# A change to a kernel

A Trainium2 kernel in raw Bass. Each change is traced through the code before it is run; then its result is given, and at the end why.

## The reference

~~~python
import numpy as np
import jax
import jax.numpy as jnp
def _softmax(x, axis=-1):
    return jax.nn.softmax(x, axis=axis)
def _gelu(x):
    return jax.nn.gelu(x, approximate=True)
def _silu(x):
    return jax.nn.silu(x)
def _sigmoid(x):
    return jax.nn.sigmoid(x)
def _layernorm(x, axis=-1, eps=1e-05):
    m = jnp.mean(x, axis=axis, keepdims=True)
    v = jnp.var(x, axis=axis, keepdims=True)
    return (x - m) / jnp.sqrt(v + eps)
def _scatter_add(tgt, idx, src, axis=0):
    return tgt.at[idx].add(src)
def _segment_sum(src, seg, n):
    return jax.ops.segment_sum(src, seg, n)
kernel_name = 'mk_adj_preln_d2_adj_r2_67c38e'
def setup_inputs(seed: int=0):
    np.random.seed(seed)
    _w = jnp.asarray
    def _rec_inputs():
        import jax
        import jax.numpy as jnp
        _gk = jax.random.key(seed)
        x = -0.006082 + 1.001 * jax.random.normal(jax.random.fold_in(_gk, 1), (8192, 64), jnp.float32)
        _w = (1.0 + jnp.arange(8192, dtype=jnp.float32)) ** (-0.5)
        _w = _w / _w.mean()
        _pij = jnp.clip(0.000244141 * _w[:, None] * _w[None, :], 0.0, 1.0)
        _a = jax.random.uniform(jax.random.fold_in(_gk, 2), (8192, 8192)) < _pij
        adj = _a.astype(jnp.int32)
        return (x, adj)
    x, adj = _rec_inputs()
    def _L0_gnn_setup():
        import jax, jax.numpy as jnp
        import numpy as np
        ALPHA = 0.2
        NEG_INF = -9000000000000000.0
        key = jax.random.key(seed)
        k1, k2, k3, k4 = jax.random.split(key, 4)
        N, F_IN, F_OUT = (512, 64, 64)
        h = jax.random.normal(k1, (N, F_IN), dtype=jnp.float32)
        adj = jax.random.randint(k2, (N, N), 0, 2, dtype=jnp.int32)
        lim_W = 1.414 * np.sqrt(6.0 / (F_IN + F_OUT))
        W = jax.random.uniform(k3, (F_IN, F_OUT), minval=-lim_W, maxval=lim_W, dtype=jnp.float32)
        lim_a = 1.414 * np.sqrt(6.0 / (2 * F_OUT + 1))
        a = jax.random.uniform(k4, (2 * F_OUT, 1), minval=-lim_a, maxval=lim_a, dtype=jnp.float32)
        return {'h': h, 'adj': adj, 'W': W, 'a': a}
    _L0_gnn_all = _L0_gnn_setup()
    _L0_gnn_in = {k: v for k, v in _L0_gnn_all.items() if k in ('W', 'a')}
    del _L0_gnn_all
    def _L1_gnn_setup():
        import jax, jax.numpy as jnp
        import numpy as np
        ALPHA = 0.2
        MASK_VAL = -9000000000000000.0
        key = jax.random.key(seed)
        k1, k2, k3 = jax.random.split(key, 3)
        N, D = (4096, 64)
        h = jax.random.normal(k1, (N, D), dtype=jnp.float32)
        adj = jax.random.randint(k2, (N, N), 0, 2, dtype=jnp.int32)
        a = jax.random.normal(k3, (2 * D, 1), dtype=jnp.float32) * (1.414 / np.sqrt(D))
        return {'h': h, 'adj': adj, 'a': a}
    _L1_gnn_all = _L1_gnn_setup()
    _L1_gnn_in = {k: v for k, v in _L1_gnn_all.items() if k in ('a',)}
    del _L1_gnn_all
    return {'x': x, 'adj': adj, 'L0_gnn_W': _L0_gnn_in['W'], 'L0_gnn_a': _L0_gnn_in['a'], 'L1_gnn_a': _L1_gnn_in['a']}
def reference(x, adj, L0_gnn_W, L0_gnn_a, L1_gnn_a):
    import jax
    import jax.numpy as jnp
    def _L0_gnn_ref(h, adj, W, a):
        import jax, jax.numpy as jnp
        import numpy as np
        ALPHA = 0.2
        NEG_INF = -9000000000000000.0
        F_OUT = W.shape[1]
        Wh = h @ W
        a1, a2 = (a[:F_OUT, 0], a[F_OUT:, 0])
        e = (Wh @ a1)[:, None] + (Wh @ a2)[None, :]
        e = jax.nn.leaky_relu(e, negative_slope=ALPHA)
        scores = jnp.where(adj > 0, e, jnp.float32(NEG_INF))
        attention = jax.nn.softmax(scores, axis=1)
        h_prime = attention @ Wh
        return jax.nn.elu(h_prime)
    def _L1_gnn_ref(h, adj, a):
        import jax, jax.numpy as jnp
        import numpy as np
        ALPHA = 0.2
        MASK_VAL = -9000000000000000.0
        D = h.shape[1]
        wh1 = h @ a[:D, :]
        wh2 = h @ a[D:, :]
        e = wh1 + wh2.T
        e = jnp.where(e > 0, e, ALPHA * e)
        scores = jnp.where(adj > 0, e, MASK_VAL)
        attention = jax.nn.softmax(scores, axis=1)
        h_prime = attention @ h
        return jax.nn.relu(h_prime)
    h = jnp.maximum(_layernorm(x, axis=-1), 0.0)
    x = x + _L0_gnn_ref(h, adj, L0_gnn_W, L0_gnn_a)
    h = jnp.maximum(_layernorm(x, axis=-1), 0.0)
    x = x + _L1_gnn_ref(h, adj, L1_gnn_a)
    return x
_drawn_inputs = setup_inputs
def setup_inputs(seed=0):
    import zlib
    import numpy as np
    out = dict(_drawn_inputs(seed))
    spreads = {}
    factors = {}
    for name, (base, spread) in spreads.items():
        noise = np.random.default_rng([zlib.crc32(name.encode()), seed]).standard_normal(out[name].shape)
        drawn = base * np.exp(spread * noise) if base else spread * noise
        out[name] = jnp.asarray(drawn.astype(out[name].dtype))
    for name, factor in factors.items():
        out[name] = (out[name] * factor).astype(out[name].dtype)
    return out
~~~

## The kernel

This version passes the check below. Parts that the changes do not touch are left out, as marked.

~~~python
import concourse.bass as bass
from concourse import mybir
from contextlib import ExitStack
F32 = mybir.dt.float32
F16 = mybir.dt.float16
I32 = mybir.dt.int32
U32 = mybir.dt.uint32
I16 = mybir.dt.int16
ALU = mybir.AluOpType
ACT = mybir.ActivationFunctionType
AX = mybir.AxisListType
P = 128
ALPHA = 0.2
EPS = 1e-5
MASKED = -9.0e15
# ... lines 16 to 20 left out
SEG = 4
RING = 4
HEAD_UNITS = [
# ... lines 24 to 27 left out
HEAD = len(HEAD_UNITS)
# ... lines 29 to 38 left out
    out, at = [], 0
# ... lines 40 to 46 left out
def take_steps(t):
    rounds, units, levels = word_rounds_of(t), len(units_of(t)), levels_of(t)
# ... lines 49 to 52 left out
class Tile:
    def __init__(self, t, i=0):
        def so_far(of, tiles=None, per_turn=RING):
            return sum(of(k) for k in (range(t) if tiles is None else tiles)) + i * (per_turn * of(t))
        self.static, self.t = t, i * RING + t
        self.par, self.ring = t % 2, t % RING
        self.pair = i * (RING // 2) + t // 2
        self.units, self.chunks, self.groups = units_of(t), chunks_of(t), groups_of(t)
        self.segments, self.levels = segments_of(t), levels_of(t)
        self.slots = 8 * sum(r for r, _ in self.units)
        self.chunk = so_far(chunks_of)
        self.unit = so_far(lambda k: len(units_of(k)))
        self.segment = so_far(lambda k: len(segments_of(k)))
        self.group = so_far(groups_of)
        self.group_static = sum(groups_of(k) for k in range(t))
        self.ring_chunks = so_far(chunks_of, range(t % RING, t, RING), 1)
        self.take_step = so_far(take_steps)
        self.score_step = so_far(score_steps)
    def groups_until(self, back):
        return self.group - sum(groups_of(k) for k in range(self.static - back + 1, self.static))
class Window:
    def __init__(self, s, i, tiles):
        self.s, self.i, self.tiles = s, i, tiles
    def back(self, k):
        return Tile(self.s - k, self.i) if 0 <= self.s - k < self.tiles else None
def each_step(eng, tiles, lag, step, start=0):
    first = -(-(HEAD + lag) // RING) * RING
# ... lines 80 to 86 left out
def gat_kernel(nc, x_d, adj_d, w_d, a0_d, a1_d, out_d):
    N, D = x_d.shape
# ... lines 89 to 93 left out
    NU = sum(len(units_of(t)) for t in range(NT))
# ... lines 95 to 110 left out
    with ctx:
        def sb(name, shape, dt=F32):
            return ctx.enter_context(nc.sbuf_tensor(name, shape, dt))
        def sem(name):
            return ctx.enter_context(nc.semaphore(name))
        def by_tile(ap, width=D):
            return ap.rearrange("p (t d) -> p t d", d=width)
# ... lines 118 to 120 left out
        table3 = by_tile(table[:, :], R)
        x_all = sb("x_all", [P, SZ])
        x3 = by_tile(x_all[:, :])
        agg = sb("agg", [P, SZ])
        agg3 = by_tile(agg[:, :])
        big_scores = agg[:, SZ - C0 * P:SZ]
        identity = sb("identity", [P, P])
        weights = sb("weights", [P, BITS * P], F16)
        before = sb("before", [P, P])
        mean_of = sb("mean_of", [P, P])
        word_no = sb("word_no", [P, WORDS])
        edge_no = sb("edge_no", [P, KMAX + EMAX], I16)
        select = sb("select", [SEG, SEG * P])
        room = sb("room", [P, NU])
        eps = sb("eps", [P, 1])
        keys = sb("keys", [P, WORDS])
# ... lines 137 to 150 left out
        total = sb("total", [P, 1])
        place = sb("place", [P, KMAX + EMAX], F16)
        edge_f = sb("edge_f", [P, C0])
# ... lines 154 to 165 stand in the diff
        slope = sb("slope", [P, SEG * P])
        mask = sb("mask", [P, SEG * P])
        leaky = sb("leaky", [P, SEG * P])
# ... lines 169 to 171 left out
        den = sb("den", [P, RING])
        no_edge = sb("no_edge", [P, 2])
        rec = sb("rec", [P, 2])
        acc = sb("acc", [P, RING * D])
        acc3 = by_tile(acc[:, :])
# ... lines 177 to 180 left out
        pair_a, pair_b = sb("pair_a", [P, 2 * D]), sb("pair_b", [P, 2 * D])
        pair_s = sb("pair_s", [P, 4])
        root2 = sb("root2", [P, 2])
        stats = sb("stats", [P, 2 * 6])
        aggr = sb("aggr", [P, 4])
# ... lines 186 to 205 left out
        consts, dve_c = sem("consts_made"), sem("dve_const_step")
# ... lines 207 to 213 left out
        gates = sem("gate")
# ... lines 215 to 217 left out
        pool_1, pool_2, pool_3 = sem("pool_sum_step"), sem("pool_x_step"), sem("pool_h_step")
# ... lines 219 to 221 left out
        pool_m = sem("reach_made")
        class Table:
            def __init__(self, n):
                def s(name):
                    return sem(f"{name}_t{n}")
                self.n, self.layer = n, {0: 0, 2: 0, 3: 1}[n]
                self.step, self.act, self.var, self.root, self.h = (
                    s("dve_step"), s("act_step"), s("var_made"), s("root_made"), s("h_made"))
                self.wT_ps, self.wT, self.wa_ps, self.wa = s("wT_ps"), s("wT"), s("wa_ps"), s("wa")
                self.hT_ps, self.hT, self.rows_ps, self.rows = s("hT_ps"), s("hT"), s("rows_ps"), s("rows")
                self.mean_ps, self.mean, self.stored = s("mean_ps"), s("mean"), s("stored")
        class Attention:
            def __init__(self, n):
                def s(name):
                    self.signals.append(sem(f"{name}_{n}"))
                    return self.signals[-1]
                self.n, self.signals = n, []
                self.index_copied, self.rows_in = s("index_copied"), [s(f"rows_in{r}") for r in range(RING)]
                self.s2T_turned, self.s2T_made, self.s2_spread = s("s2T_turned"), s("s2T_made"), s("s2_spread")
                self.slope_made, self.distance_made, self.s2_read = (
                    s("slope_made"), s("distance_made"), s("s2_read"))
                self.masked, self.dve, self.shifted, self.probs = (
                    s("masked"), s("dve_score_step"), s("shifted"), s("probs_made"))
                self.turned, self.turned_copied, self.group_summed = (
                    s("turned"), s("turned_copied"), s("group_summed"))
                self.copied = s("sums_copied")
        class Dense:
            def __init__(self, n, spare=None):
                def s(name):
                    return spare.signals.pop() if spare else sem(f"dense_{name}_{n}")
                self.n = n
                self.s2, self.adj, self.dve, self.shifted, self.probs = (
                    s("s2"), s("adj_in"), s("dve_step"), s("shifted"), s("probs"))
                self.turned, self.copied, self.summed, self.done = s("turned"), s("copied"), s("summed"), s("done")
                self.post, self.neg, self.exp, self.x_in, self.x_out = s("post"), s("neg"), s("exp"), s("x_in"), s("x_out")
        first_table, dense_tables = Table(0), [Table(2), Table(3)]
        layers = [Attention(0), Attention(1)]
# ... lines 259 to 271 stand in the diff
        def gate(eng):
            eng.sem_inc(gates, 1)
        def col(ap, at, n=1):
            return ap[:, bass.ds(at, n)]
        def tiles_of(ap3, t, n=1):
            return ap3[:, bass.ds(t, n), :]
# ... lines 278 to 283 left out
        def rows_dma(eng, to_dram, ap_d, ap3, s):
            for part, view in ((slice(0, HEAD), head_of(ap_d)), (slice(HEAD, NT), tail_of(ap_d))):
                a, b = (view, ap3[:, part, :]) if to_dram else (ap3[:, part, :], view)
                eng.dma_start(a, b).then_inc(s, 16)
# ... lines 288 to 292 left out
        def _(sp):
            def load_tile(w):
                cur = w.back(0)
                if cur:
                    if cur.static >= 2:
                        sp.wait_ge(casts, cur.t * 2 - 2)
                    src = adj_head[w.s] if w.s < HEAD else adj_tail[w.i * RING + (w.s - HEAD)]
                    sp.dma_start(adj[cur.par][:, :], src).then_inc(adj_in[cur.par], 16)
                done = w.back(12)
                if done and w.s % 2 == 0:
                    sp.wait_ge(row_made, done.pair + 1)
# ... lines 304 to 339 left out
            with sp.If(dense < 1):
                def store(w):
                    done = w.back(3)
                    if done and w.s % RING == RING - 1:
                        sp.wait_ge(out_pairs, done.pair + 2)
# ... lines 345 to 347 left out
                        else:
                            dst = tail_of(out_d)[:, bass.ds(w.i * RING + (done.static - HEAD), RING), :]
                        sp.dma_start(dst, src).then_inc(out_in, 16)
                each_step(sp, NT, 3, store)
                sp.wait_ge(out_in, NT // RING * 16)
            with sp.If(dense > 0):
                rows_dma(sp, False, x_d, x3, x_again)
                for L, B in zip(dense_layers, dense_tables):
                    dense_loads(L, B)
                    sp.wait_ge(L.post, 1)
                    if L.n == 0:
                        rows_dma(sp, False, x_d, by_tile(x_b), L.x_in)
# ... lines 360 to 368 left out
        def _(pool):
            G = nc.gpsimd
            def make_consts():
                G.memset(identity[:, :], 0.0).then_inc(consts, 1)
                G.memset(before[:, :], 1.0).then_inc(consts, 1)
                pool.wait_ge(consts, 2)
                G.affine_select(out=identity[:, :], in_=identity[:, :], compare_op=ALU.not_equal, fill=1.0,
                                base=0, pattern=[[-1, P]], channel_multiplier=1).then_inc(consts, 1)
                G.affine_select(out=before[:, :], in_=before[:, :], compare_op=ALU.is_gt, fill=0.0,
                                base=0, pattern=[[1, P]], channel_multiplier=-1).then_inc(consts, 1)
                G.iota(word_no[:, :], [[1, WORDS]], base=-OFFSET, channel_multiplier=0,
                       allow_small_or_imprecise_dtypes=True).then_inc(consts, 1)
# ... lines 381 to 386 stand in the diff
                G.tensor_copy(index[cur.ring][:, 0:cur.chunks], col(index_all, cur.chunk, cur.chunks)
                              ).then_inc(L.index_copied, 1)
                pool.wait_ge(L.index_copied, cur.t + 1)
                gate(pool)
                for c in range(cur.chunks):
                    G.indirect_dma_start(
                        rows[cur.ring][:, c * RG:(c + 1) * RG], None, table_d[L.n],
# ... lines 394 to 416 stand in the diff
                                mean_row[0][:, :].unsqueeze(1).to_broadcast(wide), ALU.mult
                                ).then_inc(pool_1, 1)
                c.n = 2
                c.wait()
# ... lines 421 to 447 stand in the diff
            def step(w):
                if w.back(1):
                    reach_of(w.back(1))
# ... lines 451 to 468 left out
            with pool.If(dense < 1):
                pool.wait_ge(pair_out, NT // 2 * 16)
                each_step(pool, NT, RING, step2)
        @block.scalar
        def _(act):
            A = nc.scalar
            def roots(B, k, n):
                at = slice(k * (NT // n), (k + 1) * (NT // n))
                act.wait_ge(B.var, k + 1)
                A.activation(stat[:, NT:2 * NT][:, at], stat[:, 0:NT][:, at], ACT.Ln, bias=eps[:, :]
# ... lines 479 to 487 left out
            def make_table(B, quads):
                for q in quads:
# ... lines 490 to 495 left out
                    if B.layer == 0:
                        A.copy(table3[:, four, :], by_tile(rows_ps[q % 2][:, 0:4 * R], R)).then_inc(B.rows, 1)
                    else:
                        A.copy(table3[:, four, D:R], by_tile(rows_ps[q % 2][:, 0:8], 2)).then_inc(B.rows, 1)
            def mean(B):
                act.wait_ge(B.mean_ps, 1)
                A.copy(mean_row[B.layer][:, :], sum_ps[:, 0:D]).then_inc(B.mean, 1)
            def cast(cur, h):
                if h == 0:
                    act.wait_ge(adj_in[cur.par], cur.pair * 16 + 16)
# ... lines 506 to 509 left out
                gate(act)
                A.activation(signs[h][:, :], adj[cur.par][:, h * HALF:(h + 1) * HALF], ACT.Sign,
                             accum_out=degree[cur.par][:, h:h + 1]).then_inc(casts, 1)
            def probs(L, t):
                act.wait_ge(L.shifted, t.t + 1)
                if t.static >= RING:
                    if L.n == 0:
                        act.wait_ge(recs, t.pair - 1)
                    else:
                        act.wait_ge(out_pairs, t.pair - 1)
                gate(act)
                sc = scores_of(t)
                A.activation(sc, sc, ACT.Exp, bias=shift[t.par][:, :],
                             accum_out=den[:, t.ring:t.ring + 1]).then_inc(L.probs, 1)
            def copy_s2(L, t, k):
                n = t.segments[k][3]
                act.wait_ge(L.s2T_turned, t.segment + (k + 1))
                A.copy(s2T[0:n, :], s2T_ps[0:n, 0:P]).then_inc(L.s2T_made, 1)
            def slopes(L, t, k):
                u, c0, e0, n = t.segments[k]
                g, w = t.segment + k, n * P
                if t.static or k:
                    act.wait_ge(L.masked, g)
                act.wait_ge(L.s2_spread, g + 1)
                gate(act)
# ... lines 535 to 541 stand in the diff
                    n = len(chunks) * P
                    act.wait_ge(L.turned, t.group + (k + 1))
                    if t.group_static + k >= 2:
                        act.wait_ge(L.group_summed, t.group + k - 1)
                    gate(act)
                    A.copy(buffer[:, 0:n], turned_ps[:, 0:n]).then_inc(L.turned_copied, 1)
            def step(w):
                L = layers[0]
                cur, t3, t4 = w.back(0), w.back(3), w.back(4)
                if t4:
                    probs(L, t4)
                if cur and w.s:
                    cast(cur, 0)
                if t3:
                    copy_s2(L, t3, 0)
# ... lines 557 to 563 stand in the diff
                        copy_s2(L, t3, k)
                        slopes(L, t3, k)
                if t4:
                    copy_turned(L, t4)
                if w.s % 2 == 0 and w.back(6):
                    a = w.back(6)
                    act.wait_ge(neg_made, a.pair + 1)
                    A.activation(pair_b[:, :], pair_b[:, :], ACT.Exp).then_inc(exp_made, 1)
                if w.s % 2 and w.back(7):
                    a = w.back(7)
                    act.wait_ge(var_made, a.pair + 1)
                    if a.static >= 2:
                        act.wait_ge(pool_3, a.pair * 9)
                    gate(act)
                    A.activation(root2[:, :], aggr[:, :].rearrange("p (t v) -> p t v", v=2)[:, :, 1],
                                 ACT.Ln, bias=eps[:, :]).then_inc(act_r, 1)
                    act.wait_ge(act_r, a.pair + 1)
                    A.activation(root2[:, :], root2[:, :], ACT.Exp, scale=-0.5).then_inc(root_made, 1)
            def step2(w):
                L = layers[1]
                cur, t1 = w.back(0), w.back(1)
                if cur:
                    copy_s2(L, cur, 0)
                if t1:
                    probs(L, t1)
                if cur:
                    slopes(L, cur, 0)
                    for k in range(1, len(cur.segments)):
                        copy_s2(L, cur, k)
                        slopes(L, cur, k)
                if t1:
                    copy_turned(L, t1)
            def dense_attend(L):
                with act.Fori(0, NT) as i:
                    act.wait_ge(L.shifted, i + 1)
                    gate(act)
                    A.activation(dense_scores, dense_scores, ACT.Exp, bias=shift[0][:, :],
                                 accum_out=den[:, 0:1]).then_inc(L.probs, 1)
# ... lines 602 to 608 left out
            first = Window(0, 0, NT).back(0)
# ... lines 610 to 628 left out
            with act.If(dense > 0):
                for L, B in zip(dense_layers, dense_tables):
# ... lines 631 to 634 left out
                    mean(B)
# ... lines 636 to 640 left out
        def _(dve):
            V = nc.vector
            def make_consts():
                c = Steps(dve, dve_c)
                c.inc(V.memset(eps[:, :], EPS))
                c.inc(V.memset(mean_of[:, :], 1.0 / N))
                at = 0
                for t in range(HEAD):
                    for _, chunks in units_of(t):
# ... lines 650 to 656 stand in the diff
                    c.inc(V.tensor_scalar(weights[:, b * P:(b + 1) * P], identity[:, :], float(1 << b),
                                          None, ALU.mult))
                c.wait()
                return c.n
            def normalise(B, k, n, src3, centred3, square3, out3):
                at, m = slice(k * (NT // n), (k + 1) * (NT // n)), NT // n
                c = Steps(dve, B.step, 12 * k)
                var, _, y, z, mean = (stat[:, j * NT:(j + 1) * NT][:, at] for j in range(5))
                wide = (P, m, D)
                src, centred, square, out = (a[:, at, :] for a in (src3, centred3, square3, out3))
                c(V.tensor_reduce(mean, src, AX.X, ALU.add))
                c(V.tensor_scalar(mean, mean, 1.0 / D, None, ALU.mult))
                c(V.tensor_tensor(centred, src, mean.unsqueeze(2).to_broadcast(wide), ALU.subtract))
                c(V.tensor_tensor(square, centred, centred, ALU.mult))
                c(V.tensor_reduce(var, square, AX.X, ALU.add))
                V.tensor_scalar(var, var, 1.0 / D, None, ALU.mult).then_inc(B.var, 1)
                dve.wait_ge(B.var, k + 1)
                c(V.tensor_scalar(mean, var, EPS, None, ALU.add))
                dve.wait_ge(B.root, k + 1)
                c(V.tensor_tensor(z, y, y, ALU.mult))
                c(V.tensor_tensor(z, z, mean, ALU.mult))
                c(V.tensor_scalar(z, z, -0.5, 1.5, ALU.mult, ALU.add))
                c(V.tensor_tensor(z, y, z, ALU.mult))
                c(V.tensor_tensor(centred, centred, z.unsqueeze(2).to_broadcast(wide), ALU.mult))
# ... lines 681 to 683 left out
            def take(cur):
                c = Steps(dve, dve_t, cur.take_step)
# ... lines 686 to 720 left out
                c.wait()
# ... lines 722 to 738 left out
                if cur.static >= 2:
                    dve.wait_ge(edged, cur.unit - len(units_of(cur.static - 1)))
# ... lines 741 to 746 left out
                c.wait()
# ... lines 748 to 753 left out
                V.scalar_tensor_tensor(out=col(missed, cur.t), in0=d[:, 0:1], scalar=d[:, 1:2],
                                       in1=found_n, op0=ALU.add, op1=ALU.subtract).then_inc(counted, 1)
                assert c.n == take_steps(cur.static), (cur.static, c.n, take_steps(cur.static))
            def index_of(t):
                dve.wait_ge(edged, t.unit + len(t.units))
# ... lines 759 to 762 left out
                V.tensor_reduce(edge_f[:, 0:n], e, AX.X, ALU.add).then_inc(dve_i, 1)
                dve.wait_ge(dve_i, t.t + 1)
                V.tensor_scalar(col(index_all, t.chunk, n), edge_f[:, 0:n], float(-WORDS), 0.0, ALU.add,
                                ALU.max).then_inc(indexed, 1)
            def place_of(cur):
                nu = len(cur.units)
                dve.wait_ge(summed, cur.t + 1)
                V.tensor_copy(col(first_all, cur.unit, nu), starts_ps[:, 0:nu]).then_inc(firsts, 1)
                dve.wait_ge(firsts, cur.t + 1)
                for u, (r, chunks) in enumerate(cur.units):
                    if cur.static or u:
                        dve.wait_ge(edged, cur.unit + u)
                    V.tensor_scalar(place[:, 0:8 * r + chunks * P],
                                    edge_no[:, KMAX - 8 * r:KMAX + chunks * P],
                                    col(first_all, cur.unit + u), None, ALU.is_equal).then_inc(placed, 1)
            def score(L, cur):
                c = Steps(dve, L.dve, cur.score_step)
                sc = scores_of(cur)
                for k, (u, c0, e0, n) in enumerate(cur.segments):
                    g, w = cur.segment + k, n * P
                    dve.wait_ge(L.slope_made, g + 1)
                    V.scalar_tensor_tensor(out=leaky[:, 0:w], in0=s2_ps[:, 0:w], scalar=col(s1[L.n], cur.t),
# ... lines 785 to 791 stand in the diff
                    dve.wait_ge(L.s2_read, g + 1)
                    c.wait()
                    gate(dve)
                    V.tensor_tensor_reduce(
                        out=sc[:, c0 * P:c0 * P + w], in0=leaky[:, 0:w], in1=mask[:, 0:w], scale=1.0,
                        scalar=FLOOR, op0=ALU.add, op1=ALU.max, accum_out=top[:, k:k + 1]
# ... lines 798 to 800 left out
                if len(cur.segments) > 1:
                    m = top[:, 7:8]
                    c(V.tensor_reduce(m, top[:, 0:len(cur.segments)], AX.X, ALU.max))
                if cur.static >= 2:
                    dve.wait_ge(L.probs, cur.t - 1)
                V.tensor_scalar(shift[cur.par][:, :], m, -1.0, None, ALU.mult).then_inc(L.shifted, 1)
                dve.wait_ge(L.shifted, cur.t + 1)
                assert c.n == score_steps(cur.static) - 0, (cur.static, c.n)
            def copy_sum(L, t):
                dve.wait_ge(L.group_summed, t.group + t.groups)
                if L.n == 0 and t.static >= RING:
                    dve.wait_ge(neg_made, t.pair - 1)
                V.tensor_copy(acc3[:, t.ring:t.ring + 1, :], sum_ps[:, 0:D].unsqueeze(1)
                              ).then_inc(L.copied, 1)
            def reciprocals(a, s, pairs_done):
                d = den[:, a.ring:a.ring + 2]
                c = Steps(dve, s, pairs_done * 2)
                c(V.tensor_scalar(no_edge[:, :], d, 0.5, None, ALU.is_lt))
                c(V.tensor_tensor(rec[:, :], d, no_edge[:, :], ALU.add))
            def variance(a):
                dve.wait_ge(x1_made, a.pair + 1)
                if a.static >= 2:
                    dve.wait_ge(pool_3, a.pair * 9)
# ... lines 824 to 829 stand in the diff
            def dot(a):
                dve.wait_ge(h_made, a.pair + 1)
                for k in range(2):
                    for j, out in enumerate((s1[1][:, bass.ds(a.t + k, 1)],
                                             table3[:, bass.ds(a.t + k, 1), D])):
                        ins = V.scalar_tensor_tensor(
                            out=dots[:, :].unsqueeze(1), in0=table3[:, bass.ds(a.t + k, 1), 0:D], scalar=1.0,
                            in1=a_row[:, j * D:(j + 1) * D].unsqueeze(1), op0=ALU.mult, op1=ALU.mult,
                            accum_out=out)
                        if (k, j) == (1, 1):
                            ins.then_inc(row_made, 1)
                            dve.wait_ge(row_made, a.pair + 1)
                        else:
                            ins.then_inc(dve_d, 1)
                            dve.wait_ge(dve_d, a.pair * 3 + (2 * k + j + 1))
            def step(w):
# ... lines 846 to 854 left out
                if w.s % 2 and w.back(5):
                    a = w.back(5)
                    if a.static >= 2:
                        dve.wait_ge(neg_made, a.pair)
                    reciprocals(a, dve_r, a.pair)
# ... lines 860 to 866 left out
            def judge():
                c = Steps(dve, dve_f)
                dve.wait_ge(counted, NT)
# ... lines 870 to 878 stand in the diff
                dve.wait_ge(fault_sum, 1)
                V.tensor_scalar(flag[0:1, 0:1], edges_ps[0:1, 256:257], 0.0, None, ALU.is_gt
                                ).then_inc(flag_made, 1)
                dve.wait_ge(flag_made, 1)
            out_step = sem("dve_out_step")
            def finish(a):
                wide = (P, 2, D)
                c = Steps(dve, out_step, a.pair * 6)
                c.wait() if a.static else None
                reciprocals(a, out_step, a.pair * 3)
                c.n = 2
                c(V.reciprocal(rec[:, :], rec[:, :]))
                c.inc(V.tensor_tensor(by_tile(pair_a[:, :]), acc3[:, a.ring:a.ring + 2, :],
                                      rec[:, :].unsqueeze(2).to_broadcast(wide), ALU.mult))
                c(V.tensor_tensor(by_tile(pair_b[:, :]), no_edge[:, :].unsqueeze(2).to_broadcast(wide),
                                  mean_row[1][:, :].unsqueeze(1).to_broadcast(wide), ALU.mult))
                c(V.tensor_tensor(pair_a[:, :], pair_a[:, :], pair_b[:, :], ALU.add))
                x = tiles_of(x3, a.t, 2)
                V.scalar_tensor_tensor(out=x, in0=by_tile(pair_a[:, :]), scalar=0.0, in1=x, op0=ALU.max,
                                       op1=ALU.add).then_inc(out_pairs, 1)
                dve.wait_ge(out_pairs, a.pair + 1)
# ... lines 900 to 908 left out
            def dense_attend(L):
# ... lines 910 to 912 left out
                with dve.Fori(0, NT) as i:
# ... lines 914 to 936 left out
                    c.wait()
                    dve.sem_inc(L.done, 1)
                    assert c.n == per_tile, c.n
            def dense_divide(L, c):
# ... lines 941 to 944 left out
                wide = (P, NT, D)
# ... lines 946 to 960 left out
            with dve.If(dense > 0):
                dve.wait_ge(x_again, 32)
                normalise(dense_tables[0], 0, 1, x3, by_tile(centred_b), by_tile(square_b), agg3)
                for L, B in zip(dense_layers, dense_tables):
                    dve.wait_ge(B.mean, 1)
# ... lines 966 to 979 left out
                    else:
                        dve.wait_ge(L.x_in, 16)
                        V.scalar_tensor_tensor(out=agg[:, :], in0=agg[:, :], scalar=0.0, in1=x_b,
                                               op0=ALU.max, op1=ALU.add).then_inc(L.x_out, 1)
        @block.tensor
        def _(pe):
# ... lines 986 to 1010 left out
            def mean(B):
# ... lines 1012 to 1016 left out
            def words_of(cur, h):
                pe.wait_ge(casts, cur.t * 2 + (h + 1))
                if h == 0 and cur.static >= 2:
                    pe.wait_ge(counted, cur.t - 1)
                for b in range(BITS // 2):
                    bit = h * (BITS // 2) + b
                    last = T.matmul(packed[cur.par][:, :], weights[:, bit * P:(bit + 1) * P],
                                    signs[h][:, b * WORDS:(b + 1) * WORDS], start=(bit == 0),
                                    stop=(bit == BITS - 1))
                last.then_inc(packs, 1)
# ... lines 1027 to 1031 left out
            def pack_edges(t):
                slot, chunk = 0, 0
                for u, (r, chunks) in enumerate(t.units):
                    pe.wait_ge(placed, t.unit + (u + 1))
                    for c in range(chunks):
                        at = 2 * (chunk + c)
                        for k in range(8 * r):
                            src = 8 * r - k + c * P
                            last = T.matmul(edges_ps[:, at:at + 2], place[:, src:src + P],
                                            values[t.par][:, 2 * (slot + k):2 * (slot + k) + 2],
                                            start=(k == 0), stop=(k == 8 * r - 1))
                    last.then_inc(edged, 1)
                    slot += 8 * r
                    chunk += chunks
            def turn_s2(L, t, k):
                u, c0, e0, n = t.segments[k]
                if k == 0:
                    pe.wait_ge(L.rows_in[t.ring], (t.ring_chunks + t.chunks) * 16)
# ... lines 1050 to 1053 left out
            def spread_s2(L, t, k):
                n = t.segments[k][3]
                pe.wait_ge(L.s2T_made, t.segment + (k + 1))
                if t.static or k:
                    pe.wait_ge(L.s2_read, t.segment + k)
                for c in range(n):
                    last = T.matmul(s2_ps[:, c * P:(c + 1) * P], select[0:n, c * P:(c + 1) * P],
                                    s2T[0:n, :], start=True, stop=True)
                last.then_inc(L.s2_spread, 1)
            def turn_probs(L, t, k):
                if k == 0:
                    pe.wait_ge(L.probs, t.t + 1)
                if t.static or k:
                    pe.wait_ge(L.turned_copied, t.group + k)
                chunks, _ = place_of_group(t, k)
                sc = scores_of(t)
                for c in chunks:
                    last = T.transpose(turned_ps[:, (c % 4) * P:(c % 4 + 1) * P],
                                       sc[:, c * P:(c + 1) * P], identity[:, :])
                last.then_inc(L.turned, 1)
            def sum_rows(L, t):
                for k in range(t.groups):
                    if k:
                        turn_probs(L, t, k)
# ... lines 1078 to 1081 left out
                    for c in chunks:
                        last = T.matmul(sum_ps[:, 0:D], buffer[:, (c % 4) * P:(c % 4 + 1) * P],
                                        rows[t.ring][:, c * RG:c * RG + D], start=(c == 0),
                                        stop=(c == t.chunks - 1))
                    last.then_inc(L.group_summed, 1)
            def step(w):
                L = layers[0]
                cur, t1, t3, t4 = (w.back(k) for k in (0, 1, 3, 4))
                if t3:
                    turn_s2(L, t3, 0)
                if cur and w.s:
                    words_of(cur, 0)
                if t1:
                    starts(t1)
                if t3:
                    spread_s2(L, t3, 0)
                if t4:
                    turn_probs(L, t4, 0)
                if cur and w.s:
                    words_of(cur, 1)
                if t3:
                    for k in range(1, len(t3.segments)):
                        turn_s2(L, t3, k)
                        spread_s2(L, t3, k)
                if t1:
                    pack_edges(t1)
                if t4:
                    sum_rows(L, t4)
            def step2(w):
                L = layers[1]
                cur, t1 = w.back(0), w.back(1)
                if cur:
                    turn_s2(L, cur, 0)
                    spread_s2(L, cur, 0)
                if t1:
                    turn_probs(L, t1, 0)
                if cur:
                    for k in range(1, len(cur.segments)):
                        turn_s2(L, cur, k)
                        spread_s2(L, cur, k)
                if t1:
                    sum_rows(L, t1)
# ... lines 1124 to 1127 left out
            def dense_attend(L):
                with pe.Fori(0, NT) as i:
                    pe.wait_ge(L.probs, i + 1)
                    for q in range(NT // 4):
# ... lines 1132 to 1135 left out
                        pe.wait_ge(L.copied, i * (NT // 4) + (q + 1))
                        for k in range(4):
                            c = 4 * q + k
                            last = T.matmul(sum_ps[:, 0:D], probsT[0][:, k * P:(k + 1) * P],
# ... lines 1140 to 1146 stand in the diff
            first = Window(0, 0, NT).back(0)
            pe.wait_ge(dve_c, 3 + sum(len(units_of(t)) for t in range(HEAD)) + 1 + BITS)
            words_of(first, 0)
            words_of(first, 1)
            make_table(B, range(NT // 8, NT // 4), PIECES)
            mean(B)
            pe.wait_ge(B.mean, 1)
            each_step(pe, NT, 8, step)
            pe.wait_ge(fault_made, 1)
            T.matmul(edges_ps[0:1, 256:257], fault[:, 2:3], fault[:, 3:4], start=True, stop=True
# ... lines 1157 to 1159 left out
            with pe.If(dense < 1):
                pe.wait_ge(pool_3, NT // 2 * 9)
# ... lines 1162 to 1167 left out
            with pe.If(dense > 0):
                for L, B in zip(dense_layers, dense_tables):
# ... lines 1170 to 1173 left out
                    mean(B)
                    pe.wait_ge(B.mean, 1)
# ... lines 1176 to 1188 left out
~~~

## The check

Each version is built for the chip and then run in the instruction-level simulator with its race detector on. The run must end, and the outputs must be finite and agree with the reference within bounds. A version can fail by a data race, a semaphore race, a deadlock, NaN or inf, wrong values, a read of memory that it has not written, or a refusal by the build. The simulator fills memory that was never written with NaN and refuses most reads of bytes that still belong to an earlier tile.

## Change 1, to the kernel above

~~~diff
--- before.py
+++ after.py
@@ -154,12 +154,14 @@
         missed = sb("missed", [P, NT])
         count_all = sb("count_all", [P, NU])
         first_all = sb("first_all", [P, NU])
-        middle = sb("middle", [P, NU])
-        half_count = sb("half_count", [P, NU])
-        reach = sb("reach", [P, NU])
+        filled = sb("filled", [P, NU])
         index_all = sb("index_all", [P, NCH], U32)
         fault = sb("fault", [P, 4])
         flag = sb("flag", [1, 1], I32)
+        halves = sb("halves", [P, len(HEAD_UNITS[0])])
+        half_count = [sb(f"half_count{r}", [P, len(HEAD_UNITS[0])]) for r in range(RING)]
+        middle = [sb(f"middle{r}", [P, len(HEAD_UNITS[0])]) for r in range(RING)]
+        reach = [sb(f"reach{r}", [P, len(HEAD_UNITS[0])]) for r in range(RING)]
         index = [sb(f"index{r}", [P, C0 if r == 0 else CMAX], U32) for r in range(RING)]
         rows = [sb(f"rows{r}", [P, (C0 if r == 0 else CMAX) * RG]) for r in range(RING)]
         s2T = sb("s2T", [SEG, P])
@@ -259,13 +261,15 @@
         dense_layers = [Dense(0, layers[1]), Dense(1)]
         block = ctx.enter_context(nc.Block())
         class Steps:
-            def __init__(self, eng, s, base=0):
-                self.eng, self.s, self.base, self.n = eng, s, base, 0
+            def __init__(self, eng, s, base=0, gated=False):
+                self.eng, self.s, self.base, self.n, self.gated = eng, s, base, 0, gated
             def inc(self, ins):
                 self.n += 1
                 ins.then_inc(self.s, 1)
             def wait(self):
                 self.eng.wait_ge(self.s, self.base + self.n)
+                if self.gated:
+                    gate(self.eng)
             def __call__(self, ins):
                 self.inc(ins)
                 self.wait()
@@ -381,6 +385,7 @@
                 G.iota(edge_no[:, :], [[1, KMAX + EMAX]], base=-KMAX, channel_multiplier=0,
                        allow_small_or_imprecise_dtypes=True).then_inc(consts, 1)
                 G.memset(h_sum[:, :], 0.0).then_inc(consts, 1)
+                G.memset(halves[:, :], 0.5).then_inc(consts, 1)
             def gather(L, cur):
                 if cur.static >= RING:
                     pool.wait_ge(L.group_summed, cur.groups_until(RING))
@@ -394,23 +399,24 @@
                         bass.IndirectOffsetOnAxis(ap=index[cur.ring][:, c:c + 1], axis=0)
                     ).then_inc(L.rows_in[cur.ring], 16)
             def reach_of(cur):
-                n = len(cur.units)
-                count = col(count_all, cur.unit, n)
+                n, r = len(cur.units), cur.ring
+                c = Steps(pool, pool_m, cur.t * 4, gated=True)
                 pool.wait_ge(firsts, cur.t + 1)
-                G.tensor_scalar(col(half_count, cur.unit, n), count, -0.5, 0.5, ALU.mult, ALU.add
-                                ).then_inc(pool_m, 1)
-                G.tensor_scalar(col(reach, cur.unit, n), count, 0.5, -0.25, ALU.mult, ALU.add
-                                ).then_inc(pool_m, 1)
-                pool.wait_ge(pool_m, cur.t * 3 + 2)
-                G.tensor_tensor(col(middle, cur.unit, n), col(half_count, cur.unit, n),
-                                col(first_all, cur.unit, n), ALU.subtract).then_inc(pool_m, 1)
+                gate(pool)
+                c(G.tensor_tensor(half_count[r][:, 0:n], col(count_all, cur.unit, n), halves[:, 0:n], ALU.mult))
+                c(G.tensor_tensor(middle[r][:, 0:n], half_count[r][:, 0:n], col(first_all, cur.unit, n),
+                                  ALU.subtract))
+                c.inc(G.tensor_scalar(middle[r][:, 0:n], middle[r][:, 0:n], 0.5, None, ALU.add))
+                c.inc(G.tensor_scalar(reach[r][:, 0:n], half_count[r][:, 0:n], -0.25, None, ALU.add))
             def sums(a):
-                c = Steps(pool, pool_1, a.pair * 3)
+                c = Steps(pool, pool_1, a.pair * 3, gated=True)
                 wide = (P, 2, D)
                 r = a.ring
                 pool.wait_ge(recs, a.pair + 1)
+                gate(pool)
                 if a.static >= 2:
                     pool.wait_ge(pool_3, a.pair * 9)
+                    gate(pool)
                 G.tensor_tensor(by_tile(pair_a[:, :]), acc3[:, r:r + 2, :],
                                 rec[:, :].unsqueeze(2).to_broadcast(wide), ALU.mult).then_inc(pool_1, 1)
                 G.tensor_tensor(by_tile(pair_b[:, :]), no_edge[:, :].unsqueeze(2).to_broadcast(wide),
@@ -421,27 +427,29 @@
                 c(G.tensor_tensor(pair_a[:, :], pair_a[:, :], pair_b[:, :], ALU.add))
                 G.tensor_scalar(pair_b[:, :], pair_a[:, :], 0.0, None, ALU.min).then_inc(neg_made, 1)
             def residual(a):
-                c = Steps(pool, pool_2, a.pair * 3)
+                c = Steps(pool, pool_2, a.pair * 3, gated=True)
                 pool.wait_ge(exp_made, a.pair + 1)
+                gate(pool)
                 c.inc(G.tensor_scalar(pair_b[:, :], pair_b[:, :], -1.0, None, ALU.add))
                 c(G.tensor_scalar(pair_a[:, :], pair_a[:, :], 0.0, None, ALU.max))
                 c(G.tensor_tensor(pair_a[:, :], pair_a[:, :], pair_b[:, :], ALU.add))
                 G.tensor_tensor(tiles_of(x3, a.t, 2), by_tile(pair_a[:, :]), tiles_of(x3, a.t, 2), ALU.add
                                 ).then_inc(x1_made, 1)
             def normal(a):
-                c = Steps(pool, pool_3, a.pair * 9)
-                v, z = pair_s[:, 0:2], pair_s[:, 2:4]
-                var = aggr[:, :].rearrange("p (t v) -> p t v", v=2)[:, :, 1]
+                c = Steps(pool, pool_3, a.pair * 9, gated=True)
+                v, z, wide = pair_s[:, 0:2], pair_s[:, 2:4], (P, 2, D)
+                mean, var = (aggr[:, :].rearrange("p (t v) -> p t v", v=2)[:, :, k] for k in range(2))
                 pool.wait_ge(root_made, a.pair + 1)
+                gate(pool)
+                c.inc(G.tensor_tensor(by_tile(pair_a[:, :]), tiles_of(x3, a.t, 2),
+                                      mean.unsqueeze(2).to_broadcast(wide), ALU.subtract))
                 c.inc(G.tensor_scalar(v, var, EPS, None, ALU.add))
                 c(G.tensor_tensor(z, root2[:, :], root2[:, :], ALU.mult))
                 c(G.tensor_tensor(z, z, v, ALU.mult))
                 c(G.tensor_scalar(z, z, -0.5, 1.5, ALU.mult, ALU.add))
                 c(G.tensor_tensor(z, z, root2[:, :], ALU.mult))
-                for k in range(2):
-                    c.inc(G.tensor_scalar(pair_a[:, k * D:(k + 1) * D], x3[:, bass.ds(a.t + k, 1), :],
-                                          aggr[:, 2 * k:2 * k + 1], z[:, k:k + 1], ALU.subtract, ALU.mult))
-                c.wait()
+                c(G.tensor_tensor(by_tile(pair_a[:, :]), by_tile(pair_a[:, :]),
+                                  z.unsqueeze(2).to_broadcast(wide), ALU.mult))
                 c(G.tensor_scalar(pair_a[:, :], pair_a[:, :], 0.0, None, ALU.max))
                 G.tensor_copy(table3[:, bass.ds(a.t, 2), 0:D], by_tile(pair_a[:, :])).then_inc(h_made, 1)
                 c(G.tensor_tensor(h_sum[:, :], h_sum[:, :], pair_a[:, :], ALU.add))
@@ -535,7 +543,7 @@
                 A.activation(slope[:, 0:w], s2_ps[:, 0:w], ACT.Identity, bias=col(s1_slope[L.n], t.t),
                              scale=ALPHA).then_inc(L.slope_made, 1)
                 A.activation(mask[:, 0:w], edge_no[:, KMAX + e0:KMAX + e0 + w], ACT.Abs,
-                             bias=col(middle, t.unit + u)).then_inc(L.distance_made, 1)
+                             bias=middle[t.ring][:, u:u + 1]).then_inc(L.distance_made, 1)
             def copy_turned(L, t):
                 for k in range(t.groups):
                     chunks, buffer = place_of_group(t, k)
@@ -557,7 +565,7 @@
                 if cur and w.s:
                     cast(cur, 1)
                 if t3:
-                    act.wait_ge(pool_m, t3.t * 3 + 3)
+                    act.wait_ge(pool_m, t3.t * 4 + 4)
                     gate(act)
                     slopes(L, t3, 0)
                     for k in range(1, len(t3.segments)):
@@ -650,7 +658,7 @@
                         c.inc(V.memset(room[:, at:at + 1], float(chunks * P)))
                         at += 1
                 c.inc(V.memset(room[:, at:NU], float(TAIL_UNITS[0][1] * P)))
-                dve.wait_ge(consts, 7)
+                dve.wait_ge(consts, 8)
                 c.inc(V.tensor_copy(select[:, :].rearrange("k (c p) -> k c p", p=P),
                                     identity[0:SEG, 0:SEG].unsqueeze(2).to_broadcast((SEG, SEG, P))))
                 for b in range(BITS):
@@ -785,7 +793,7 @@
                                            in1=slope[:, 0:w], op0=ALU.add, op1=ALU.max
                                            ).then_inc(L.s2_read, 1)
                     dve.wait_ge(L.distance_made, g + 1)
-                    c.inc(V.tensor_scalar(mask[:, 0:w], mask[:, 0:w], col(reach, cur.unit + u), MASKED,
+                    c.inc(V.tensor_scalar(mask[:, 0:w], mask[:, 0:w], reach[cur.ring][:, u:u + 1], MASKED,
                                           ALU.is_gt, ALU.mult))
                     if k == 0 and cur.static >= 2:
                         dve.wait_ge(L.turned, cur.groups_until(2))
@@ -824,6 +832,7 @@
                 for k in range(2):
                     V.bn_stats(stats[:, 6 * k:6 * k + 6], x3[:, bass.ds(a.t + k, 1), :]).then_inc(dve_v, 1)
                 dve.wait_ge(dve_v, a.pair * 3 + 2)
+                gate(dve)
                 V.bn_aggr(aggr[:, 0:2], stats[:, 0:6]).then_inc(dve_v, 1)
                 V.bn_aggr(aggr[:, 2:4], stats[:, 6:12]).then_inc(var_made, 1)
                 dve.wait_ge(var_made, a.pair + 1)
@@ -870,9 +879,9 @@
                 dve.wait_ge(firsts, NT)
                 c.inc(V.tensor_reduce(fault[:, 0:1], missed[:, :], AX.X, ALU.max,
                                       apply_absolute_value=True))
-                c(V.tensor_tensor(half_count[:, :], first_all[:, :], count_all[:, :], ALU.add))
-                c(V.tensor_tensor(half_count[:, :], half_count[:, :], room[:, :], ALU.subtract))
-                c.inc(V.tensor_reduce(fault[:, 1:2], half_count[:, :], AX.X, ALU.max))
+                c(V.tensor_tensor(filled[:, :], first_all[:, :], count_all[:, :], ALU.add))
+                c(V.tensor_tensor(filled[:, :], filled[:, :], room[:, :], ALU.subtract))
+                c.inc(V.tensor_reduce(fault[:, 1:2], filled[:, :], AX.X, ALU.max))
                 c(V.memset(fault[:, 3:4], 1.0))
                 V.tensor_scalar(fault[:, 2:3], fault[:, 0:1], fault[:, 1:2], 0.0, ALU.max, ALU.is_gt
                                 ).then_inc(fault_made, 1)
@@ -1140,7 +1149,7 @@
                                             table3[:, c, 0:D], start=(c == 0), stop=(c == NT - 1))
                     last.then_inc(L.summed, 1)
             B = first_table
-            pe.wait_ge(consts, 7)
+            pe.wait_ge(consts, 8)
             pe.wait_ge(w_in, 6 * 16)
             turn_weights(B)
             make_table(B, range(0, NT // 8), PIECES)
~~~

### Trace

1. The diff, hunk by hunk.
- Buffers: `middle`, `half_count`, `reach` `[P, NU]` go; `filled [P, NU]`, `halves`, and three rings of four buffers `[P, len(HEAD_UNITS[0])]` come.
- `Steps`: a `gated` flag, which adds `gate(self.eng)` after a wait (semaphore `gates`).
- Pool `make_consts`: one more memset, `halves` = 0.5, on `consts`.
- `reach_of`: new arithmetic, 4 increments of `pool_m` per tile in place of 3.
- `sums`, `residual`, `normal`: gates; `normal` uses two wide tensor ops in place of two `tensor_scalar` (`pair_a`, `aggr`, `pool_3`).
- `slopes`: bias from `middle[t.ring]`; ACT's wait becomes `t3.t * 4 + 4`.
- DVE: `consts` 8; `score` reads `reach[cur.ring]`; a gate in `variance`; `judge` uses `filled`.
- PE: `consts` 8.

2. `halves` and `consts`. One memset is added, and both printed waits move from 7 to 8. Who makes `halves` visible to Pool's own read? The Trainium skill says consecutive Pool instructions are no barrier between Q7 cores, but each core serves its own 16 partitions, and both instructions cover all 128. Beyond that, `reach_of` waits `firsts`, made by DVE after its `consts` 8 wait in `make_consts`. That chain closes the read.

3. `pool_m` counts. Tile t has base 4t: `c(...)` waits 4t+1, `c(...)` waits 4t+2, then two `c.inc` give 4t+3 and 4t+4. For t=0: 1, 2, 3, 4; for t=63: 253, 254, 255, 256. When Pool waits 4t+1, exactly 4t+1 increments have been issued, so all earlier ones must be in. ACT's `t3.t * 4 + 4` covers `middle` and `reach`. DVE reads `reach` after `distance_made`, which ACT raises after that wait. The counts agree.

4. Ring reuse in the first layer. Does Pool's write for tile t overtake reads for tile t-4, which share `r`? Pool waits `firsts` ≥ t+1, raised by DVE in `place_of(t)`. Reads of t-4 are slopes at lag 3 and score afterwards; `reach_of` is at lag 1. DVE's `score` waits `distance_made` for ACT's read and does `c.wait()` after its own read of `reach`. If `score(t-4)` precedes `place_of(t)` on DVE, the write is ordered. The DVE `step` lines are left out, so that order is not shown; no race is shown either.

5. The `normal` count. New order: subtract 1, v 2, z 3, z 4, z 5, z 6, multiply 7, max 8, `h_sum` 9, matching `a.pair * 9`. Subtract and v are issued without a wait, but the wait at 3 covers both before use. The broadcasts of `mean` and `z` over D are SBUF reads of two elements; GpSimd touches no PSUM. The value (x - mean) * z is the old one. Could the first write of `pair_a` meet an old reader? `x1_made` follows the read of `pair_a` in `residual`, and DVE's `var_made` and ACT's `root_made` follow that; ordered. `residual` still has 3 increments, and `sums` still reaches 3 from `c.n = 2`.

6. `reach_of` arithmetic. Old: `half_count = -0.5*count + 0.5`, then `middle = half_count - first`, so middle = -(first + (count-1)/2). New: `half_count[r] = count * 0.5`, then `middle = half_count - first`, then + 0.5, so middle = count/2 - first + 0.5. Reach is count/2 - 0.25 in both. The sign of the count term in `middle` has flipped. Might a sign elsewhere repair it? `slopes` computes `mask = |edge + middle|` and `score` applies `is_gt` against `reach`, times `MASKED`; neither has changed in that respect.

7. The direction of `first` and `count`, checked. In `pack_edges`, `src = 8*r - k + c*P` reads `place`, whose column value is `edge_no` = m + cP - k, equal to `first` when slot m + cP = first + k. So a row's edges occupy first .. first+count-1, and `judge`, adding `first + count` and subtracting `room`, confirms that both are positive. Take first = 10, count = 4. Old middle = -11.5: slots 10..13 give 1.5, 0.5, 0.5, 1.5, all ≤ 1.75; slot 14 gives 2.5 and is masked. New middle = 2 - 10 + 0.5 = -7.5: slot 10 gives 2.5, masked; 11 to 13 give 3.5 to 5.5, masked; slots 6..9 give 1.5, 0.5, 0.5, 1.5, unmasked. Each row therefore attends to the slots just before its own, which hold other rows' edges. With first = 0 every slot is masked.

8. What that does to the output. Every destination row with at least one edge loses all its own edges in layer 0. The scores stay finite, since `MASKED` is -9.0e15 and a floor is applied. The value of `FLOOR` is left out, so whether a wholly masked row gets den = 0, which `no_edge` catches, or a uniform softmax is not shown. Either is finite and is not the attention the reference asks for.

9. Second layer. ACT's `step2` calls `slopes(L, cur, 0)` for L = layers[1], which now reads `middle[t.ring]`. After layer 0 the four buffers of each ring hold, in column 0, the last four tiles (N = 8192, so NT = 64: tiles 60..63). For tile 0 the read takes tile 60's column. Does Pool refill them? Part of Pool's `step2` may lie in lines 451 to 468, left out; the diff touches none of it, and ACT's `step2` prints no `pool_m` wait. If no refill stands there, `middle` and `reach` are stale for tiles 0..59. If one did, the sign of step 6 would be wrong there too.

10. `judge`. `filled` is written by DVE before each read, `c(...)` waits each step, and `first_all + count_all - room` is unchanged. The flag therefore should not divert the run to the dense path, so the sparse path's faulty mask reaches the output.

11. Weighing. The semaphores count out and no new unordered access is shown. The fault of steps 6 and 7 is certain on every schedule and is met first, in layer 0; the ring that keeps only four tiles for layer 1 is a second, likely fault of the same kind. The forecast is a run that ends with finite outputs far from the reference.

Verdict before the run: it gives wrong values (chance of passing: 3 in 100).

### Result

The version gave wrong values.

~~~text
output 0 (8192, 64): relative error 6.396e-01 (under 2e-2 is asked for); farthest at (4502, 39): -0.12546849250793457 for 5.732545852661133
~~~

## Trying a fix

Steps 6 and 7 found the flipped count sign, behind 6.396e-01 and likely the -0.125 against 5.733 at (4502, 39). Step 9 names the likely second fault: four-tile rings read again in layer 1. A repair needs the old centre, and `middle` and `reach` stored for every unit.

~~~diff
--- before.py
+++ after.py
@@ -161,6 +161,6 @@
         halves = sb("halves", [P, len(HEAD_UNITS[0])])
         half_count = [sb(f"half_count{r}", [P, len(HEAD_UNITS[0])]) for r in range(RING)]
-        middle = [sb(f"middle{r}", [P, len(HEAD_UNITS[0])]) for r in range(RING)]
-        reach = [sb(f"reach{r}", [P, len(HEAD_UNITS[0])]) for r in range(RING)]
+        middle = sb("middle", [P, NU])
+        reach = sb("reach", [P, NU])
         index = [sb(f"index{r}", [P, C0 if r == 0 else CMAX], U32) for r in range(RING)]
         rows = [sb(f"rows{r}", [P, (C0 if r == 0 else CMAX) * RG]) for r in range(RING)]
@@ -405,8 +405,9 @@
                 gate(pool)
                 c(G.tensor_tensor(half_count[r][:, 0:n], col(count_all, cur.unit, n), halves[:, 0:n], ALU.mult))
-                c(G.tensor_tensor(middle[r][:, 0:n], half_count[r][:, 0:n], col(first_all, cur.unit, n),
-                                  ALU.subtract))
-                c.inc(G.tensor_scalar(middle[r][:, 0:n], middle[r][:, 0:n], 0.5, None, ALU.add))
-                c.inc(G.tensor_scalar(reach[r][:, 0:n], half_count[r][:, 0:n], -0.25, None, ALU.add))
+                c(G.tensor_tensor(col(middle, cur.unit, n), half_count[r][:, 0:n], col(first_all, cur.unit, n),
+                                  ALU.add))
+                c.inc(G.tensor_scalar(col(middle, cur.unit, n), col(middle, cur.unit, n), -1.0, 0.5,
+                                      ALU.mult, ALU.add))
+                c.inc(G.tensor_scalar(col(reach, cur.unit, n), half_count[r][:, 0:n], -0.25, None, ALU.add))
             def sums(a):
                 c = Steps(pool, pool_1, a.pair * 3, gated=True)
@@ -544,5 +545,5 @@
                              scale=ALPHA).then_inc(L.slope_made, 1)
                 A.activation(mask[:, 0:w], edge_no[:, KMAX + e0:KMAX + e0 + w], ACT.Abs,
-                             bias=middle[t.ring][:, u:u + 1]).then_inc(L.distance_made, 1)
+                             bias=col(middle, t.unit + u)).then_inc(L.distance_made, 1)
             def copy_turned(L, t):
                 for k in range(t.groups):
@@ -794,5 +795,5 @@
                                            ).then_inc(L.s2_read, 1)
                     dve.wait_ge(L.distance_made, g + 1)
-                    c.inc(V.tensor_scalar(mask[:, 0:w], mask[:, 0:w], reach[cur.ring][:, u:u + 1], MASKED,
+                    c.inc(V.tensor_scalar(mask[:, 0:w], mask[:, 0:w], col(reach, cur.unit + u), MASKED,
                                           ALU.is_gt, ALU.mult))
                     if k == 0 and cur.static >= 2:
~~~

For first = 10 and count = 4 the centre is again -(2 + 10) + 0.5 = -11.5, so slots 10 to 13 lie within 1.75. Full-width columns survive into layer 1 and need no reuse order. The four `pool_m` increments per tile stay. New risks are small: `filled` and the small buffers now stand beside two full-width ones, so space could matter, and the first fault could hide another in `normal`, whose nine counts add up. Chance of passing: 88 in 100.

The patched version passed the check.

The run confirms that the two mends together suffice; neither was tested alone, and the patched version was not run on a chip. The patch cures the sign and gives back a column per unit, at the cost of the rings for `middle` and `reach`. That layer 1 read stale columns remains a guess at Pool's left-out `step2`. Refilling the rings in that `step2` would be another place, with a wait in ACT's `step2`.

## Why change 1 failed

The rule is the code's own: `slopes` takes the distance of a slot from the centre by adding `middle`, so `middle` must be the negated centre, with `first` and the count under one sign. Before the change one multiply-add carried the minus for the count, and the subtraction carried it for `first_all`. The likely second rule is that a buffer read by both layers needs either a column for every unit, which `[P, NU]` gave, or a refill, ordered with its readers, for the second layer. The first rule comes from arithmetic, so a chip would compute the same wrong mask (not run).

The trace in hindsight. Steps 6 and 7 decided it, by comparing both formulas for `middle` and running one row through the mask; both hold. The result fits step 10: output that wrong points to the sparse path, since nothing printed in the dense path reads `middle`. The runs do not settle step 9, whose refill could only stand in Pool's left-out lines, since the patch mended both places at once. They leave open the `FLOOR` question of step 8 too. The patched version has the sign right, and its full-width `middle` and `reach` remove the reuse of those rings in steps 4 and 9; `half_count` stays a ring, which Pool alone writes and reads.

To carry over. When a scalar multiply-add is split into tensor operations, rewrite the whole expression with its signs and put one row through the mask. When a per-unit buffer shrinks to a ring, list every later pass that reads it.
